# A change to a kernel

A Trainium2 kernel in raw Bass. Each change is traced through the code before it is run; then its result is given, and at the end why.

## The inputs

From the reference program:

~~~python
kernel_name = 'mk_hybrid_d1_jaxref_r4_de6e15'
~~~

The reference program's inputs, by name, type and shape:

~~~text
L0_attn_a_x: float32 [8, 512, 256]
L0_attn_a_ln1_g: float32 [256]
L0_attn_a_ln1_b: float32 [256]
L0_attn_a_ln2_g: float32 [256]
L0_attn_a_ln2_b: float32 [256]
L0_attn_a_rms_w: float32 [256]
L0_attn_a_in_proj_w: float32 [256, 512]
L0_attn_a_conv_w: float32 [256, 4]
L0_attn_a_conv_b: float32 [256]
L0_attn_a_x_proj_w: float32 [256, 96]
L0_attn_a_dt_proj_w: float32 [64, 256]
L0_attn_a_dt_proj_b: float32 [256]
L0_attn_a_A_log: float32 [256, 16]
L0_attn_a_D_param: float32 [256]
L0_attn_a_out_proj_w: float32 [256, 256]
L0_attn_a_ffn_w1: float32 [256, 1024]
L0_attn_a_ffn_b1: float32 [1024]
L0_attn_a_ffn_w2: float32 [1024, 256]
L0_attn_a_ffn_b2: float32 [256]
L0_attn_b_w_att_val: float32 [16, 16, 16]
L0_attn_b_wv_w: float32 [256, 256]
L0_attn_b_wv_b: float32 [256]
L0_attn_b_out_w: float32 [256, 256]
L0_attn_b_out_b: float32 [256]
L0_ffn_wf: float32 [256, 256]
L0_ffn_uf: float32 [256, 256]
L0_ffn_bf: float32 [256]
L0_ffn_wi: float32 [256, 256]
L0_ffn_ui: float32 [256, 256]
L0_ffn_bi: float32 [256]
L0_ffn_wc: float32 [256, 256]
L0_ffn_uc: float32 [256, 256]
L0_ffn_bc: float32 [256]
L0_ffn_wo: float32 [256, 256]
L0_ffn_uo: float32 [256, 256]
L0_ffn_bo: float32 [256]
L0_ffn_in_c: float32 [256]
~~~

## The kernel

This version passes the check below. Parts that the changes do not touch are left out, as marked.

~~~python
import numpy as np
import concourse.bass as bass
from concourse import mybir
from contextlib import ExitStack
F32 = mybir.dt.float32
BF16 = mybir.dt.bfloat16
ALU = mybir.AluOpType
ACT = mybir.ActivationFunctionType
AXIS = mybir.AxisListType
P = 128
D = 256
NB, L = 8, 512
NT = L // P
NF = D // P
NS = 16
SG = 4
EB = P // SG
NJ = D // EB
TAPS = 4
RANK = 64
HID = 4 * D
NH, HD = 16, 16
HU = NH // 2
VW = 32
EPS = 1e-5
VEC = {}
# ... lines 27 to 29 left out
NVEC = sum(w for _, w in VEC.values())
ROWS = ["ln1_g", "ln1_b", "ffn_b2", "bo"]
ATT_ROWS = ["wv_b", "out_b"]
OPS = {
# ... lines 34 to 41 left out
def marks(after):
    for mark in after:
        if isinstance(mark, list):
            yield from marks(mark)
        elif mark is not None:
            yield mark
def op(name, *operands, **modes):
    return name, operands, modes
def size(ap):
    return int(np.prod(ap.shape[1:]))
# ... lines 52 to 67 left out
    def __init__(self, queue, issues, after, sem, by):
        self.queue, self.issues, self.after, self.sem, self.by = queue, issues, after, sem, by
    def start(self):
        return max([self.queue.free] + [Queue.due.get(m, 0.0) for m in marks(self.after)])
# ... lines 72 to 96 left out
    def __init__(self, sem, slow=1.0, least=0.0):
        self.sem, self.count, self.passed, self.steps, self.least = sem, 0, {}, [], least
        self.free, self.slow = 0.0, slow
    def waits(self, after):
        need = {}
        for mark in marks(after):
            s, v = mark
            if v > self.passed.get(s, 0):
                need[s] = max(need.get(s, 0), v)
        return list(need.items())
    def do(self, issue, *after):
        return Step(self, [issue], after, self, 1)
    def quiet(self, issue, *after):
        return Step(self, [issue], after, None, 0)
    def group(self, issues, *after):
        return Step(self, issues, after, self, 1)
    def emit(self, eng):
        for need, issue, sem, by in self.steps:
            for s, v in need:
                eng.wait_ge(s, v)
            name, operands, modes = issue
            ins = OPS[name](eng)(*operands, **modes)
            if sem is not None:
                ins.then_inc(sem, by)
class Arrival:
    issued, free = 0.0, 0.0
    def __init__(self, sem):
        self.sem, self.count = sem, 0
    def load(self, queue, out, in_, *after):
        return Step(queue, [op("dma_start", out, in_)], after, self, 16)
class Ring:
    def __init__(self, items):
        self.items = [(x, None) for x in items]
    def take(self):
        return self.items.pop(0)
    def give(self, item, *marks):
        self.items.append((item, list(marks)))
WAIT = "wait"
def grab(ring):
    while not ring.items:
        yield WAIT
    return ring.take()
def until(there):
    while not there():
        yield WAIT
class Stream:
    def __init__(self, steps):
        self.steps, self.step, self.over, self.handicap = steps, WAIT, False, 0.0
    def go(self, mark=None):
        try:
            self.step = self.steps.send(mark)
        except StopIteration:
            self.over = True
# ... lines 150 to 168 left out
def build(nc, t_in, out):
    ctx = ExitStack()
    with ctx:
        sem = lambda name: ctx.enter_context(nc.semaphore(name))
        Queue.due, Arrival.issued, Arrival.free = {}, 0.0, 0.0
        pe, act, dve, sp = (Queue(sem(n)) for n in ("pe_done", "act_done", "dve_done", "sp_done"))
        pool = Queue(sem("pool_done"), 2.05, 950.0)
        arrive = lambda name: Arrival(sem(name))
        ARENA = 53180
        arena = ctx.enter_context(nc.sbuf_tensor("arena", [P, ARENA], F32))
# ... lines 179 to 193 left out
        psum = ctx.enter_context(nc.psum_tensor("psum", [P, 8, L], F32))
        bank = lambda i: psum[:, i, :]
        dram = lambda name, shape, dt: nc.dram_tensor(name, shape, dt, kind="Internal").ap()
# ... lines 197 to 199 left out
        part_dram = [dram(f"parts{i}", (2, 3, D, L), BF16) for i in range(2)]
# ... lines 201 to 220 left out
        row = lambda name: rows[:, ROWS.index(name), :]
        over_tiles = lambda r: r.unsqueeze(1).to_broadcast([P, NT, D])
# ... lines 223 to 232 left out
        xc = [sb(NF, L) for _ in range(2)]
# ... lines 234 to 243 left out
        dd_out = sb(NF, 2, L)
        NSLOT = 6
        ddb = sb(NSLOT, 2, L)
        bcb = [sb(2, 2, L) for _ in range(2)]
# ... lines 248 to 254 left out
        on = sb(NT, HU * HD)
# ... lines 256 to 267 left out
        cuo = sb(NT, D)
        x2 = [sb(NT, D) for _ in range(3)]
        x_ring = Ring([sb(NT * D) for _ in range(4)])
        tmp2 = Ring([sb(NT * D) for _ in range(3)])
# ... lines 272 to 274 left out
        parts = [sb(3, NF, L, dt=BF16) for _ in range(2)]
# ... lines 276 to 278 left out
        tok = lambda v: v.rearrange("p (t d) -> p t d", t=NT)
        feat = lambda v: v.rearrange("p (f t) -> p f t", f=NF)
        load = w_small.load
# ... lines 282 to 286 left out
        small_ready = load(sp, rows, t_in["rows"].partition_broadcast(P)).now()
# ... lines 288 to 306 left out
        def start_state(*after):
            z = pool.do(op("memset", c_state, 0.0), *after).now()
            for f in range(NF):
                z = pool.do(op("tensor_scalar", c_state[:, f, :], c_state[:, f, :], col("in_c", f), None, ALU.add), z, small_ready).now()
            return z
        def normalise(src, dst, ready, which, free=None):
            st, m, r = stats[which], mv[which], rstd[which]
            for t in range(NT):
                a = yield dve.do(op("bn_stats", st[:, t, :], src[:, t, :]), ready)
            for t in range(NT):
                b_ = yield dve.do(op("bn_aggr", m[:, t, :], st[:, t, :]), a)
            c = yield dve.do(op("tensor_scalar", r.unsqueeze(2), m[:, :, 1:2], EPS, None, ALU.add), b_)
            c = yield pool.do(op("tensor_tensor", r, r, neg_half, ALU.pow), c, minus_half)
            for t in range(NT):
                d_ = yield dve.do(op("tensor_scalar", dst[:, t, :], src[:, t, :], m[:, t, 0:1], r[:, t:t + 1],
                                                           ALU.subtract, ALU.mult), c, free)
            return d_
        def turn(src, f, ready, to, free):
            return pe.group([op("transpose", to[:, t * P:(t + 1) * P], src[:, t, f * P:(f + 1) * P], ident)
                             for t in range(NT)], ready, free, small_ready)
        def product(outs, *after):
            for o, terms in outs:
                for k, (l, r) in enumerate(terms):
                    issue = op("matmul", o, l, r, start=k == 0, stop=k == len(terms) - 1)
                    done = yield (pe.do if k == len(terms) - 1 else pe.quiet)(issue, *after)
            return done
        def halves(v):
            return v.rearrange("p (u d) -> p u d", u=2)
        def token_halves():
            return [slice(0, 2), slice(2, 4)]
        def token_product(ps, tiles, lhsT, rhs, *after):
            return product([(halves(ps)[:, t - tiles.start, :], [(lhsT[:, k, t * P:(t + 1) * P], rhs[:, k, :]) for k in range(NF)])
                            for t in range(tiles.start, tiles.stop)], *after)
        def gate_step(b, x_new, ready, x_give, banks, tmp, state, xwo_arrive, xwo_out):
# ... lines 341 to 360 left out
            for g, (fn, sc) in [(1, (ACT.Tanh, 0.5)), (2, (ACT.Tanh, 1.0)), (0, (ACT.Tanh, 0.5))]:
                gt, free = yield from grab(tmp)
                for f in range(NF):
                    ps, ps_free = yield from grab(banks)
                    w = slice(g * D + f * P, g * D + (f + 1) * P)
                    mm = yield from product([(ps, [(wx[:, k, w], feat(xrT)[:, k, :]) for k in range(NF)]
                                              + [(uh[:, k, w], c_state[:, k, :]) for k in range(NF)])],
                                            xrT_done, ps_free, gate_ready, state["c"])
                    bias = half_bias[:, 2 * g + f:2 * g + f + 1] if g < 2 else col("bc", f)
                    done = yield act.do(op("activation", feat(gt)[:, f, :], ps, fn, bias=bias, scale=sc), mm, free, made_bias)
                    banks.give(ps, done)
                gates.append((gt, done))
                if g == 2:
                    (gi, i_ok), (gc, c_ok) = gates
                    d_ = yield dve.do(op("scalar_tensor_tensor", feat(gi), feat(gi), 1.0, feat(gc), ALU.add, ALU.mult), i_ok, c_ok)
                    tmp.give(gc, d_)
            tmp.give(xrT, mm)
            gf, f_ok = gates[2]
            a = yield dve.do(op("scalar_tensor_tensor", feat(gf), feat(gf), 1.0, c_state, ALU.add, ALU.mult), f_ok, state["c"])
            s = yield dve.do(op("tensor_tensor", gf, gf, gi, ALU.add), a, d_)
            state["c"] = yield dve.do(op("tensor_scalar", c_state, feat(gf), 0.5, None, ALU.mult), s, mm)
            for gt in (gf, gi):
                tmp.give(gt, state["c"])
        y_banks = [bank(0), bank(1)]
        banks1 = Ring([bank(i) for i in range(2, 8)])
        zeros = pool.do(op("memset", c_state, 0.0)).now()
        cleared = [act.do(op("activation", x, c_state[:, 0, :], ACT.Copy), zeros).now() for x, _ in banks1.items]
        banks1.items = [(x, [m]) for (x, _), m in zip(banks1.items, cleared)]
        state = {"c": start_state(cleared), "sent": []}
        bc_sent, bc_in = [arrive(f"bc_out{i}") for i in range(2)], [arrive(f"bc_in{i}") for i in range(2)]
        dd_sent, dd_in = arrive("dd_out"), [arrive(f"dd_in{i}") for i in range(NSLOT)]
        x_sent = [arrive(f"x_sent{i}") for i in range(2)]
        xwo_sent = [arrive(f"xwo_sent{i}") for i in range(2)]
        S = {"xc": {}, "sz": {}, "xh": {}, "xb2": {}, "dd": {}, "bc": {}, "y_free": [None] * NF, "scans": 0, "yT": {}, "du": {}, "fed": [], "scanned": [], "z": {}, "xi": {}, "convs": 0, "dd_read": {},
             "bc_read": {}, "xi_free": None, "dbc_free": None, "dd_out_free": None, "xc_free": [None, None],
             "sz_free": [None, None], "xh_free": [None, None], "ddb_free": [None] * NSLOT, "bcb_free": [None, None],
             "x_sent": {}, "bc_src": {}, "dd_src": {}, "bcb_freed": [-1, -1],
             "dd_loads": 0, "dd_used": 0, "backs": 0, "back_loads": 0, "outs": 0, "x_back_free": None, "xh_read": {}, "xh_back_free": None, "gates": 0}
        xh_sent = [arrive(f"xh_sent{i}") for i in range(4)]
        back_in = arrive("back_in")
        def back_loads():
            for b in range(NB):
                yield from until(lambda: b in S["xh"] and S["backs"] == b)
                yield back_in.load(sp, x_back, t_in["x"][b].rearrange("(t p) d -> p t d", p=P), S["x_back_free"])
                S["x_back"] = yield back_in.load(sp, xh_back, xh_dram[b % 4].rearrange("t p d -> p t d"), S["xh"][b], S["xh_back_free"])
                S["xh_read"][b] = S["x_back"]
                S["back_loads"] = b + 1
        def x_fetches():
            for b in range(1, NB):
                yield from until(lambda: b - 1 in S["xh"])
                x_loads[b] = yield load_x(b, S["xh"][b - 1])
        def mamba_front(b):
            i = b % 2
            yield from until(lambda: b in x_loads)
            x_ok = x_loads[b]
            xn_ok = yield from normalise(x_front, x_front, x_ok, 0)
            h, f2 = yield from grab(tmp)
            h0_ok = yield from normalise(x_front, tok(h), xn_ok, 0, f2)
            hg_ok = yield pool.do(op("tensor_tensor", tok(h), tok(h), over_tiles(row("ln1_g")), ALU.mult), h0_ok, small_ready)
            h_ok = yield pool.do(op("tensor_tensor", tok(h), tok(h), over_tiles(row("ln1_b")), ALU.add), hg_ok)
            xh_ok = yield pool.do(op("tensor_tensor", x_front, x_front, tok(h), ALU.add), h_ok)
            S["xh"][b] = yield xh_sent[b % 4].load(sp, xh_dram[b % 4].rearrange("t p d -> p t d"), x_front, xh_ok, S["xh_read"].get(b - 4))
            mT, f3 = yield from grab(tmp)
            for t in range(NT):
                q = yield dve.do(op("tensor_tensor_reduce", out=tok(mT)[:, t, :], in0=tok(h)[:, t, :], in1=tok(h)[:, t, :],
                                    scale=1.0, scalar=0.0, op0=ALU.mult, op1=ALU.add,
                                    accum_out=rstd[0][:, t:t + 1]), h_ok, f3)
            q = yield dve.do(op("tensor_scalar", rstd[0], rstd[0], 1.0 / D, EPS, ALU.mult, ALU.add), q)
            q = yield pool.do(op("tensor_tensor", rstd[0], rstd[0], neg_half, ALU.pow), q)
            for t in range(NT):
                m_ok = yield dve.do(op("tensor_scalar", tok(h)[:, t, :], tok(h)[:, t, :], rstd[0][:, t:t + 1], None, ALU.mult),
                                    q, xh_ok)
            for f in range(NF):
                ps, pf = yield from grab(banks1)
                turned = yield turn(tok(h), f, m_ok, ps, pf)
                mT_ok = yield act.do(op("activation", feat(mT)[:, f, :], ps, ACT.Copy, scale=col("rms_w", f)), turned, q)
                banks1.give(ps, mT_ok)
            tmp.give(h, turned)
            for part in range(2):
                if part == 0:
                    yield from until(lambda: S["convs"] >= b)
                else:
                    yield from until(lambda: S["outs"] >= b - 1)
                for f in range(NF):
                    ps, pf = yield from grab(banks1)
                    mm = yield from product([(ps, [(w_in[:, k, part * D + f * P:part * D + (f + 1) * P], feat(mT)[:, k, :])
                                                   for k in range(NF)])], mT_ok, pf, mamba_ready)
                    if part == 0:
                        xi_ok = ok = yield act.do(op("activation", xi_pad[:, f, TAPS - 1:], ps, ACT.Copy), mm, S["xi_free"], zero_pad)
                    else:
                        z_ok = ok = yield act.do(op("activation", sz[i][:, f, :], ps, ACT.Copy, scale=0.5), mm, S["sz_free"][i])
                    banks1.give(ps, ok)
            tmp.give(mT, mm)
            S["z"][b], S["xi"][b] = z_ok, xi_ok
        def mamba_middle(b):
# ... lines 456 to 458 left out
            for f in range(NF):
                w = lambda k, f=f: conv_half[:, f * TAPS + k:f * TAPS + k + 1]
                c_ok = yield dve.do(op("tensor_scalar", feat(cv)[:, f, :], xi_pad[:, f, TAPS - 1:], w(TAPS - 1),
                                                                  conv_half[:, 8 + f:9 + f], ALU.mult, ALU.add), xi_ok, fc, made_conv)
                for k in range(TAPS - 1):
                    c_ok = yield dve.do(op("scalar_tensor_tensor", feat(cv)[:, f, :], xi_pad[:, f, k:k + L], w(k),
                                                                                  feat(cv)[:, f, :], ALU.mult, ALU.add), c_ok)
            S["xi_free"] = c_ok
            S["convs"] = b + 1
            th, tz = dd_out[:, :, 0, :], dd_out[:, :, 1, :]
            th_ok = yield act.do(op("activation", th, feat(cv), ACT.Tanh), c_ok, S["dd_out_free"])
            tz_ok = yield act.do(op("activation", tz, sz[i], ACT.Tanh), z_ok, S["dd_out_free"])
            xc_ok = yield dve.do(op("scalar_tensor_tensor", xc[i], th, 1.0, feat(cv), ALU.add, ALU.mult), th_ok, S["xc_free"][i])
            tmp_middle.give(cv, xc_ok)
            S["sz"][b] = yield dve.do(op("scalar_tensor_tensor", sz[i], tz, 1.0, sz[i], ALU.add, ALU.mult), tz_ok)
            ps, pf = yield from grab(banks1)
            nr = RANK + 2 * NS
            mm = yield from product([(ps[0:nr, :], [(w_xp[:, k, :], xc[i][:, k, :]) for k in range(NF)])], xc_ok, pf)
            dbc_ok = yield act.do(op("activation", dbc[0:nr, :], ps[0:nr, :], ACT.Copy), mm, S["dbc_free"])
            banks1.give(ps, dbc_ok)
            sent = yield bc_sent[i].load(sp, bc_dram[i], dbc[RANK:nr, :], dbc_ok, S["bc_read"].get(b - 2))
            src = bc_dram[i].rearrange("(c s q g) t -> s q c g t", c=2, s=SG, q=2)
            S["bc_src"][b] = (src, sent)
            v, fv = yield from grab(tmp_middle)
            for f in range(NF):
                ps, pf = yield from grab(banks1)
                mm = yield from product([(ps, [(w_dt[0:RANK, f * P:(f + 1) * P], dbc[0:RANK, :])])], dbc_ok, pf)
                v_ok = yield act.do(op("activation", feat(v)[:, f, :], ps, ACT.Identity, bias=col("dt_b", f)), mm, fv)
                banks1.give(ps, v_ok)
            S["dbc_free"] = [mm, sent]
            u, fu = yield from grab(tmp_middle)
            ln, w_ = dd_out[:, :, 0, :], dd_out[:, :, 1, :]
            a_ok = yield dve.do(op("scalar_tensor_tensor", u, v, -1.0, v, ALU.mult, ALU.min), v_ok, fu)
            u_ok = yield act.do(op("activation", u, u, ACT.Exp), a_ok)
            w_ok = yield dve.do(op("tensor_scalar", w_, feat(u), 1.0, -1.0, ALU.add, ALU.add), u_ok, S["sz"][b])
            ln_ok = yield act.do(op("activation", ln, feat(u), ACT.Ln, bias=1.0), u_ok, xc_ok)
            r_ok = yield dve.do(op("tensor_tensor", w_, feat(u), w_, ALU.subtract), w_ok)
            s_ok = yield dve.do(op("tensor_tensor", ln, ln, w_, ALU.add), r_ok, ln_ok)
            d_ok = yield dve.do(op("scalar_tensor_tensor", ln, feat(v), 0.0, ln, ALU.max, ALU.add), s_ok)
            tmp_middle.give(u, r_ok, ln_ok)
            tmp_middle.give(v, d_ok)
            S["du"][b] = du_ok = yield pool.do(op("tensor_tensor", dd_out[:, :, 1, :], dd_out[:, :, 0, :], xc[i], ALU.mult), d_ok)
            sent = yield dd_sent.load(sp, dd_dram[i].rearrange("(f p) c t -> p f c t", p=P), dd_out, d_ok, du_ok, S["dd_read"].get(b - 2))
            S["dd_out_free"] = sent
            S["dd_src"][b] = sent
        def bc_spread():
            for b in range(NB):
                for q in range(2):
                    yield from until(lambda: b in S["bc_src"] and S["bcb_freed"][q] == b - 1)
                    src, sent = S["bc_src"][b]
                    for s in range(SG):
                        got = yield bc_in[q].load(sp, bcb[q][s * EB:(s + 1) * EB], src[s, q].partition_broadcast(EB), sent,
                                                  S["bcb_free"][q])
                    S["bc"][b, q] = got
                    S["bc_read"].setdefault(b, []).append(got)
        def dd_spread():
            for n in range(NB * NJ):
                b, j, place = n // NJ, n % NJ, n % NSLOT
                yield from until(lambda: n < S["dd_used"] + NSLOT and b in S["dd_src"])
                for s in range(SG):
                    got = yield dd_in[place].load(sp, ddb[s * EB:(s + 1) * EB, place, :, :],
                                                  dd_dram[b % 2][j * EB:(j + 1) * EB], S["dd_src"][b], S["ddb_free"][place])
                S["dd"][b, j] = got
                S["dd_read"].setdefault(b, []).append(got)
        def scan_feed(b):
            for f in range(NF):
                for q in range(2):
                    for jj in range(NJ // NF):
                        j = f * (NJ // NF) + jj
                        place = (b * NJ + j) % NSLOT
                        yield from until(lambda: (b, j) in S["dd"] and (b, q) in S["bc"])
                        hb, fh = yield from grab(hb_ring)
                        bx_ok = yield pool.do(op("tensor_tensor", hb, ddb[:, place, 1:2, :].to_broadcast([P, 2, L]),
                                                 bcb[q][:, 0, :, :], ALU.mult), S["dd"][b, j], S["bc"][b, q], fh)
                        dA, fa = yield from grab(dA_ring)
                        for g in range(2):
                            ai = j * SG + 2 * q + g
                            dA_ok = yield act.do(op("activation", dA[:, g, :], ddb[:, place, 0, :], ACT.Exp,
                                                    scale=A_neg[:, ai:ai + 1]), S["dd"][b, j], fa, made_A)
                        if q == 1:
                            S["ddb_free"][place] = [dA_ok, bx_ok]
                            S["dd_used"] += 1
                        S["fed"].append((dA, dA_ok, hb, bx_ok))
        def mamba_scan(b):
            i = b % 2
            for f in range(NF):
                for q in range(2):
                    held = []
                    for jj in range(NJ // NF):
                        yield from until(lambda: S["fed"])
                        dA, dA_ok, hb, bx_ok = S["fed"].pop(0)
                        for g in range(2):
                            h_ok = yield dve.do(op("tensor_tensor_scan", hb[:, g, :], dA[:, g, :], hb[:, g, :], 0.0,
                                                   ALU.mult, ALU.add), dA_ok, bx_ok)
                        dA_ring.give(dA, h_ok)
                        hc_ok = yield dve.do(op("tensor_tensor", hb, hb, bcb[q][:, 1, :, :], ALU.mult), h_ok)
                        held.append((hb, hc_ok))
                    if f == NF - 1:
                        S["bcb_free"][q], S["bcb_freed"][q] = hc_ok, b
                    S["scanned"].append((b, f, q, held))
        def mamba_sum(b):
            i = b % 2
            for f in range(NF):
                for q in range(2):
                    yield from until(lambda: S["scanned"])
                    _, _, _, held = S["scanned"].pop(0)
                    y_ok = yield pe.group([op("matmul", y_banks[f][jj * EB:(jj + 1) * EB, :], sel, hb[:, g, :],
                                              start=(q == 0 and g == 0), stop=(q == 1 and g == 1))
                                           for g in range(2) for jj, (hb, _) in enumerate(held)],
                                          [m for _, m in held], S["y_free"][f], small_ready)
                    for hb, _ in held:
                        hb_ring.give(hb, y_ok)
                a = yield dve.do(op("scalar_tensor_tensor", xc[i][:, f, :], xc[i][:, f, :], col("D", f), y_banks[f],
                                    ALU.mult, ALU.add), y_ok, S["du"][b])
                S["y_free"][f] = a
                S["yT"][b] = yield dve.do(op("tensor_tensor", xc[i][:, f, :], xc[i][:, f, :], sz[i][:, f, :], ALU.mult), a)
            S["sz_free"][i] = S["yT"][b]
            S["scans"] = b + 1
        def mamba_back(b):
# ... lines 578 to 580 left out
            for tiles in token_halves():
                ps, pf = yield from grab(banks1)
                mm = yield from token_product(ps, tiles, xc[i], w_out, S["yT"][b], pf)
                x1_ok = yield dve.do(op("tensor_tensor", xh_back[:, tiles, :], halves(ps), xh_back[:, tiles, :], ALU.add), mm, loaded)
                banks1.give(ps, x1_ok)
            S["xc_free"][i] = mm
            S["outs"] = b + 1
            h2, f2 = yield from grab(tmp_back)
            h2_ok = yield from normalise(xh_back, tok(h2), x1_ok, 1, f2)
            xb2_ok = yield pool.do(op("tensor_tensor", x_back, x_back, over_tiles(row("ffn_b2")), ALU.add), loaded)
            s_ok = yield pool.do(op("tensor_tensor", x_back, x_back, xh_back, ALU.add), x1_ok, xb2_ok)
            S["xh_back_free"] = [s_ok, h2_ok]
            hT, f3 = yield from grab(tmp_back)
            for f in range(NF):
                ps, pf = yield from grab(banks1)
                turned = yield turn(tok(h2), f, h2_ok, ps, pf)
                hT_ok = yield act.do(op("activation", feat(hT)[:, f, :], ps, ACT.Identity, scale=col("ln2_g", f),
                                        bias=col("ln2_b", f)), turned, f3)
# ... lines 599 to 603 left out
            nh = HID // P
            r, fr = yield from grab(tmp_back)
            r_free = [fr, fr]
            def second(c, r_ok):
                for t in range(NT):
                    done = yield (pe.do if t == NT - 1 else pe.quiet)(
                        op("matmul", halves(acc[t // 2][0])[:, t % 2, :], feat(r)[:, c % 2, t * P:(t + 1) * P], w2[:, c, :],
                           start=(c == 0 and t % 2 == 0), stop=(c == nh - 1), skip_group_check=True), r_ok, acc[0][1], acc[1][1])
                r_free[c % 2] = done
# ... lines 613 to 624 left out
            for tiles, (ps, _) in zip(token_halves(), acc):
                x_ok = yield dve.do(op("tensor_tensor", x_back[:, tiles, :], halves(ps), x_back[:, tiles, :], ALU.add), mm2, s_ok)
                banks1.give(ps, x_ok)
            sent = yield x_sent[i].load(sp, x_dram[0][b].rearrange("t p d -> p t d"), x_back, x_ok)
            S["x_sent"][b] = sent
            S["x_new"] = x_ok
        def fronts():
            for b in range(NB):
                yield from mamba_front(b)
        def middles():
            for b in range(NB):
                yield from until(lambda: b in S["z"])
                yield from mamba_middle(b)
        def feeds():
            for b in range(NB):
                yield from scan_feed(b)
        def scans():
            for b in range(NB):
                yield from mamba_scan(b)
        def sums():
            for b in range(NB):
                yield from mamba_sum(b)
        def backs():
            for b in range(NB):
                yield from until(lambda: S["scans"] > b)
                yield from mamba_back(b)
                yield from until(lambda: S["backs"] > b)
        def gates():
            for b in range(NB):
                yield from until(lambda: b in S["x_sent"])
                def give(mark):
                    S["backs"], S["x_back_free"] = b + 1, [mark, S["x_sent"][b]]
                yield from gate_step(b, x_back, S["x_new"], give, banks1, tmp_gate, state, xwo_sent, xwo_dram[0])
                S["gates"] = b + 1
        def final_state(banks, *after):
            for tiles in token_halves():
                ps, pf = yield from grab(banks)
                mm = yield from token_product(ps, tiles, c_state, uo, state["c"], pf)
                done = yield dve.do(op("tensor_tensor", cuo[:, tiles, :], halves(ps),
                                       row("bo").unsqueeze(1).to_broadcast([P, 2, D]), ALU.add), mm, *after)
                banks.give(ps, done)
            state["cuo"], state["c_read"] = done, mm
        def first_final_state():
            yield from until(lambda: S["gates"] == NB and early)
            yield from final_state(banks1, early)
        qk_rows = {"q": [0, 0, 1, 1, 0, 2], "k": [0, 1, 0, 1, 2, 0]}
        nrow = 6 * HD
        NU = 2 * NB
        x2_in, xwo_in = [arrive(f"x2_in{i}") for i in range(2)], [arrive(f"xwo_in{i}") for i in range(2)]
        part_sent = [arrive(f"part_sent{i}") for i in range(2)]
        qk_in = [arrive(f"qk_in{i}") for i in range(3)]
        nm_sent, nm_in = arrive("max_sent"), [arrive(f"max_in{i}") for i in range(3)]
        x3_sent = [arrive(f"x3_sent{i}") for i in range(2)]
        xwo2_sent = [arrive(f"xwo2_sent{i}") for i in range(2)]
        first_sent = state["sent"]
        early = []
        everything = []
        T = {"x2": {}, "x2_free": [early] * 3, "parts_free": [early, early], "v": {}, "v_free": [early] * 2,
             "qk_free": [early] * 3, "qk": {}, "part": {}, "part_read": {}, "nm": {}, "nm_free": everything,
             "nm_read": {}, "ot_free": [everything] * 2, "on_free": everything, "oT_free": everything, "mx_free": [everything] * 2,
             "x3": {}, "x_sent": {}, "rden_free": everything, "x_loaded": {}, "ready": {}, "out_loaded": {},
             "v_used": 0, "scored": [], "shifted": [], "weights": [], "ots": [], "exps": 0, "gates": 0, "ends": 0}
        def counts(queues, arrivals):
            return [(x.sem, x.count) for x in queues] + [(a.sem, a.count) for a in arrivals]
        def prepare():
            yield from until(lambda: S["scans"] == NB)
            early.extend(counts([act, dve, pool, pe], [*x_in, *xh_sent, dd_sent, *dd_in, *bc_sent, *bc_in]))
            T["y_banks"] = list(early)
            yield w_att.load(sp, w_v, kn(t_in["w_v"]), early)
            yield w_att.load(sp, att_rows, t_in["att_rows"].partition_broadcast(P), early)
            yield w_att.load(sp, w_o, kn(t_in["w_o"]), early)
            T["ready"]["w"] = yield w_att.load(sp, w_q, t_in["w_q"].rearrange("p (f m) -> p f m", f=NF), early)
            for i in range(2):
                v_set = yield pool.do(op("memset", v_sb[i], 0.0), early)
                T["ready"]["v"] = yield pool.do(op("memset", v_sb[i][:, :, :, HD:HD + 1], 1.0), v_set)
            for i in range(3):
                T["ready"]["ones"] = yield dve.do(op("memset", kp[i][nrow:nrow + 3], 1.0), early)
        def x2_fetches(first, last):
            yield from until(lambda: early)
            for b in range(first, last):
                xs, fs = yield from grab(x_ring)
                xw, fw = yield from grab(x_ring)
                xs_ok = yield x2_in[b % 2].load(sp, tok(xs), x_dram[0][b].rearrange("t p d -> p t d"), fs, early, S["x_sent"][b])
                xw_ok = yield xwo_in[b % 2].load(sp, tok(xw), xwo_dram[0][b].rearrange("t p d -> p t d"), fw, early, first_sent[b])
                T["x_loaded"][b] = xs, xs_ok, xw, xw_ok
        weave(fronts(), backs(), dd_spread(), gates(), feeds(), scans(), sums(), middles(),
              x2_fetches(0, 2), first_final_state(), bc_spread(), x_fetches(), back_loads(), prepare())
        everything.extend(counts([act, dve, pool, pe], [*x_sent, *xwo_sent]))
        state["sent"] = []
        cuo_ok = state["cuo"]
        att_ready, v_set, k_ones = T["ready"]["w"], T["ready"]["v"], T["ready"]["ones"]
        max_banks, st_banks, pv_banks, banks2 = (Ring([]) for _ in range(4))
        max_banks.items = [(x, T["y_banks"]) for x in y_banks]
        banks2.items, st_banks.items, pv_banks.items = banks1.items[0:3], banks1.items[3:5], banks1.items[5:6]
        p_ring.items = [(x, everything) for x, _ in p_ring.items]
        tmp2.items = [(x, early) for x, _ in tmp2.items]
        tmp3.items = [(x, everything) for x, _ in tmp3.items]
        def second_start():
            z = yield pool.do(op("memset", c_state, 0.0), state["c_read"])
            for f in range(NF):
                z = yield pool.do(op("tensor_scalar", c_state[:, f, :], c_state[:, f, :], col("in_c", f), None, ALU.add), z)
            state["c"], T["started"] = z, True
        def attend_front(b):
            i, i3 = b % 2, b % 3
            yield from until(lambda: b in T["x_loaded"])
            xs, xs_ok, xw, xw_ok = T["x_loaded"][b]
            a = yield pool.do(op("tensor_tensor", tok(xw), tok(xw), cuo, ALU.add), xw_ok, cuo_ok)
            a = yield act.do(op("activation", xw, xw, ACT.Tanh), a)
            x2_ok = yield pool.do(op("tensor_tensor", x2[i3], tok(xs), tok(xw), ALU.add), a, xs_ok, T["x2_free"][i3])
            x_ring.give(xs, x2_ok)
            x_ring.give(xw, x2_ok)
            xa, fa = yield from grab(tmp2)
            xa_ok = yield from normalise(x2[i3], tok(xa), x2_ok, 0, fa)
            T["x2"][b] = yield pool.do(op("tensor_tensor", x2[i3], x2[i3], over_tiles(att_rows[:, 1, :]), ALU.add), xa_ok, att_ready)
            xaT, fx = yield from grab(tmp2)
            for f in range(NF):
                ps, pf = yield from grab(banks2)
                turned = yield turn(tok(xa), f, xa_ok, ps, pf)
                k_ok = yield dve.do(op("tensor_copy", feat(xaT)[:, f, :], ps), turned, fx)
                banks2.give(ps, k_ok)
            tmp2.give(xa, turned)
            q, fq = yield from grab(tmp2)
            for f in range(NF):
                ps, pf = yield from grab(banks2)
                mm = yield from product([(ps, [(w_q[:, f, :], feat(xaT)[:, f, :])])], k_ok, pf, att_ready)
                q_ok = yield act.do(op("activation", feat(q)[:, f, :], ps, ACT.Copy), mm, fq)
                banks2.give(ps, q_ok)
            for tiles in token_halves():
                ps, pf = yield from grab(banks2)
                mm = yield from token_product(ps, tiles, feat(xaT), w_v, k_ok, pf)
                for t in range(tiles.start, tiles.stop):
                    v_ok = yield dve.do(op("tensor_tensor", v_sb[i][:, t, :, 0:HD],
                                           halves(ps)[:, t - tiles.start, :].rearrange("p (h e) -> p h e", e=HD),
                                           att_rows[:, 0, :].rearrange("p (h e) -> p h e", e=HD), ALU.add),
                                        mm, att_ready, v_set, T["v_free"][i])
                banks2.give(ps, v_ok)
            T["v"][b] = v_ok
            for n, (src, ok) in enumerate([(q, q_ok), (xaT, k_ok)]):
                pt = parts[n]
                r, fr = yield from grab(tmp2)
                a = yield dve.do(op("tensor_copy", pt[:, 0, :, :], feat(src)), ok, T["parts_free"][n])
                a = yield pool.do(op("tensor_tensor", feat(r), feat(src), pt[:, 0, :, :], ALU.subtract), a, fr)
                a = yield dve.do(op("tensor_copy", pt[:, 1, :, :], feat(r)), a)
                a = yield pool.do(op("tensor_tensor", pt[:, 2, :, :], feat(r), pt[:, 1, :, :], ALU.subtract), a)
                tmp2.give(r, a)
                tmp2.give(src, a, mm)
                sent = None
                for c in range(3):
                    sent = yield part_sent[i].load(sp, part_dram[i][n, c].rearrange("(f p) t -> p f t", p=P), pt[:, c], a, T["part_read"].get(b - 2))
                T["parts_free"][n] = sent
            T["part"][b] = sent
        def fetches():
            for u in range(NU):
                yield from until(lambda: u // 2 in T["part"] and u < T["exps"] + 3)
                b, f, s = u // 2, u % 2, u % 3
                for n, (name, dst) in enumerate([("q", qp[s]), ("k", kp[s])]):
                    for r, c in enumerate(qk_rows[name]):
                        got = yield qk_in[s].load(sp, dst[r * HD:(r + 1) * HD],
                                                  part_dram[b % 2][n, c, f * P:(f + 1) * P, :].rearrange("(h e) t -> e h t", e=HD),
                                                  T["part"][b], T["qk_free"][s])
                T["qk"][u] = got
                if f == 1:
                    T["part_read"][b] = [T["qk"][u - 1], got]
        def attend_scores(u):
            s = u % 3
            for h in range(HU):
                for t in range(NT):
                    ps, pf = yield from grab(max_banks)
                    mm = yield from product([(ps, [(qp[s][0:nrow, h, t * P:(t + 1) * P], kp[s][0:nrow, h, :])])], T["qk"][u], pf)
                    T["scored"].append((ps, mm))
        def attend_max(u):
            s, m = u % 3, mx[u % 2]
            for n in range(HU * NT):
                yield from until(lambda: T["scored"])
                ps, mm = T["scored"].pop(0)
                m_ok = yield dve.do(op("tensor_reduce", m[:, n:n + 1], ps, AXIS.X, ALU.max), mm, T["mx_free"][u % 2])
                max_banks.give(ps, m_ok)
            ps, pf = yield from grab(max_banks)
            n = HU * NT
            turned = yield pe.do(op("transpose", ps[0:n, 0:P], m, ident), m_ok, pf)
            T["mx_free"][u % 2] = turned
            a = yield dve.do(op("tensor_scalar", nm[0:n, :], ps[0:n, 0:P], -1.0, None, ALU.mult), turned, T["nm_free"])
            max_banks.give(ps, a)
            for c in range(3):
                a = yield dve.do(op("tensor_copy", nm_parts[0:n, c, :], nm[0:n, :]), a, T["nm_free"])
                if c < 2:
                    a = yield dve.do(op("tensor_tensor", nm[0:n, :], nm[0:n, :], nm_parts[0:n, c, :], ALU.subtract), a)
            sent = yield nm_sent.load(sp, max_dram[u % 2].rearrange("c r t -> r c t"), nm_parts[0:n], a, T["nm_read"].get(u - 2))
            T["nm_free"] = sent
            T["nm"][u] = yield nm_in[s].load(sp, qp[s][nrow:nrow + 3, :, :], max_dram[u % 2].rearrange("c (h r) t -> c h (r t)", h=HU), sent)
            T["nm_read"][u] = T["nm"][u]
        def attend_exp(u):
            s = u % 3
            for q in range(2):
                for kt in range(NT):
                    held = []
                    for h in range(q * 4, q * 4 + 4):
                        st, sf = yield from grab(st_banks)
                        mm = yield from product([(st, [(kp[s][0:nrow + 3, h, kt * P:(kt + 1) * P], qp[s][0:nrow + 3, h, :])])],
                                                T["nm"][u], T["qk"][u], k_ones, sf)
                        T["shifted"].append((st, mm))
            T["qk_free"][s] = mm
            T["exps"] = u + 1
        def attend_exp2(u):
            for n in range(2 * NT):
                held = []
                for _ in range(4):
                    yield from until(lambda: T["shifted"])
                    st, mm = T["shifted"].pop(0)
                    pt, pf = yield from grab(p_ring)
                    p_ok = yield act.do(op("activation", pt, st, ACT.Exp, scale=HD ** -0.5), mm, pf)
                    st_banks.give(st, p_ok)
                    held.append((pt, p_ok))
                T["weights"].append(held)
# ... lines 839 to 857 left out
        def attend_end(u):
# ... lines 859 to 861 left out
            for tiles in token_halves():
# ... lines 863 to 868 left out
                for t in range(tiles.start, tiles.stop):
                    on_ok = yield dve.do(op("tensor_tensor", on[:, t, :].rearrange("p (h e) -> p h e", e=HD),
                                            p5[:, t - tiles.start, :, 0:HD],
                                            rden[:, t, :].unsqueeze(2).to_broadcast([P, HU, HD]), ALU.mult), r_ok, T["on_free"])
                banks2.give(ps, on_ok)
            T["ot_free"][u % 2] = turned
# ... lines 875 to 877 left out
            T["on_free"] = turned
            oT_ok = yield act.do(op("activation", oT[:, f, :], ps, ACT.Copy), turned, T["oT_free"] if f == 0 else None)
            banks2.give(ps, oT_ok)
            if f == 0:
                T["oT_half"] = oT_ok
                return
            i3 = b % 3
            for tiles in token_halves():
                ps, pf = yield from grab(banks2)
                mm = yield from token_product(ps, tiles, oT, w_o, oT_ok, T["oT_half"], pf)
                x3_ok = yield dve.do(op("tensor_tensor", x2[i3][:, tiles, :], halves(ps), x2[i3][:, tiles, :], ALU.add), mm, T["x2"][b])
                banks2.give(ps, x3_ok)
            T["oT_free"] = mm
            T["x3"][b] = x3_ok
            T["x_sent"][b] = yield x3_sent[b % 2].load(sp, x_dram[1][b].rearrange("t p d -> p t d"), x2[i3], x3_ok)
        def second_gate(b):
            def give(mark):
                T["x2_free"][b % 3] = [mark, T["x_sent"][b]]
            yield from gate_step(b, x2[b % 3], T["x3"][b], give, banks2, tmp3, state, xwo2_sent, xwo_dram[1])
        def attend_fronts():
            for b in range(NB):
                yield from until(lambda: T["v_used"] >= b - 1 and T["gates"] >= b - 2)
                yield from attend_front(b)
        def attend_all_scores():
            for u in range(NU):
                yield from until(lambda: u in T["qk"])
                yield from attend_scores(u)
        def attend_maxes():
            for u in range(NU):
                yield from attend_max(u)
        def attend_exps():
            for u in range(NU):
                yield from until(lambda: u in T["nm"])
                yield from attend_exp(u)
        def attend_exps2():
            for u in range(NU):
                yield from attend_exp2(u)
        def attend_all_values():
            for u in range(NU):
                yield from until(lambda: T["ends"] >= u - 1)
                yield from attend_values(u)
        def attend_ends():
            for u in range(NU):
                yield from until(lambda: T["ots"])
                yield from attend_end(u)
                T["ends"] = u + 1
        def second_gates():
            for b in range(NB):
                yield from until(lambda: b in T["x3"] and "started" in T)
                yield from second_gate(b)
                T["gates"] = b + 1
        out_sent = [arrive(f"out_sent{i}") for i in range(2)]
        out_in = [arrive(f"out_in{i}") for i in range(NB)]
        def out_fetches():
            yield from until(lambda: T["ends"] == NU)
            over = counts([act, dve, pool, pe], [*part_sent, *qk_in, *nm_in])
            for b in range(NB):
                yield from until(lambda: len(state["sent"]) > b)
                yield out_in[b].load(sp, out_x[b], x_dram[1][b].rearrange("t p d -> p t d"), over, T["x_sent"][b])
                T["out_loaded"][b] = yield out_in[b].load(sp, out_xwo[b], xwo_dram[1][b].rearrange("t p d -> p t d"), over,
                                                          state["sent"][b])
        def out_step(b):
            loaded = T["out_loaded"][b]
            a = yield (pool if b % 3 == 2 else dve).do(op("tensor_tensor", out_xwo[b], out_xwo[b], cuo, ALU.add), loaded, state["cuo"])
            a = yield act.do(op("activation", out_xwo[b], out_xwo[b], ACT.Tanh), a)
            a = yield dve.do(op("tensor_tensor", out_x[b], out_x[b], out_xwo[b], ALU.add), a)
            yield out_sent[b % 2].load(sp, out[b].rearrange("(t p) d -> p t d", p=P), out_x[b], a)
# ... lines 945 to 947 left out
        weave(*(out_step(b) for b in range(NB)))
        finals = [(a.sem, a.count) for a in [*out_sent, *xh_sent, *x_sent, *xwo_sent, dd_sent, *bc_sent, *x3_sent, *xwo2_sent, nm_sent, *part_sent]]
        block = ctx.enter_context(nc.Block())
        @block.sync
        def _(e):
            sp.emit(e)
            for s, v in sp.waits(finals):
                e.wait_ge(s, v)
        @block.scalar
        def _(e):
            act.emit(e)
        @block.vector
        def _(e):
            dve.emit(e)
        @block.gpsimd
        def _(e):
            pool.emit(e)
        @block.tensor
        def _(e):
            pe.emit(e)
def kernel(**inputs):
# ... lines 969 to 986 left out
    sel = np.tile(np.eye(EB, dtype=np.float32), (SG, 1))
# ... lines 988 to 997 left out
    for name, v in arrays.items():
        feed[f"{name}_dram"] = np.ascontiguousarray(v)
        t_in[name] = nc.dram_tensor(f"{name}_dram", v.shape, F32, kind="ExternalInput").ap()
    out = nc.dram_tensor("out_dram", (NB, L, D), F32, kind="ExternalOutput").ap()
# ... lines 1002 to 1005 left out
~~~

## The check

Each version is built for the chip and then run in the instruction-level simulator with its race detector on. The run must end, and the outputs must be finite and agree with the reference within bounds. A version can fail by a data race, a semaphore race, a deadlock, NaN or inf, wrong values, a read of memory that it has not written, or a refusal by the build. The simulator fills memory that was never written with NaN and refuses most reads of bytes that still belong to an earlier tile.

## Change 1, to the kernel above

~~~diff
--- before.py
+++ after.py
@@ -416,8 +416,9 @@
             xn_ok = yield from normalise(x_front, x_front, x_ok, 0)
             h, f2 = yield from grab(tmp)
             h0_ok = yield from normalise(x_front, tok(h), xn_ok, 0, f2)
-            hg_ok = yield pool.do(op("tensor_tensor", tok(h), tok(h), over_tiles(row("ln1_g")), ALU.mult), h0_ok, small_ready)
-            h_ok = yield pool.do(op("tensor_tensor", tok(h), tok(h), over_tiles(row("ln1_b")), ALU.add), hg_ok)
+            front_engine = dve if b == 0 else pool
+            hg_ok = yield front_engine.do(op("tensor_tensor", tok(h), tok(h), over_tiles(row("ln1_g")), ALU.mult), h0_ok, small_ready)
+            h_ok = yield front_engine.do(op("tensor_tensor", tok(h), tok(h), over_tiles(row("ln1_b")), ALU.add), hg_ok)
             xh_ok = yield pool.do(op("tensor_tensor", x_front, x_front, tok(h), ALU.add), h_ok)
             S["xh"][b] = yield xh_sent[b % 4].load(sp, xh_dram[b % 4].rearrange("t p d -> p t d"), x_front, xh_ok, S["xh_read"].get(b - 4))
             mT, f3 = yield from grab(tmp)
@@ -497,7 +498,7 @@
             d_ok = yield dve.do(op("scalar_tensor_tensor", ln, feat(v), 0.0, ln, ALU.max, ALU.add), s_ok)
             tmp_middle.give(u, r_ok, ln_ok)
             tmp_middle.give(v, d_ok)
-            S["du"][b] = du_ok = yield pool.do(op("tensor_tensor", dd_out[:, :, 1, :], dd_out[:, :, 0, :], xc[i], ALU.mult), d_ok)
+            S["du"][b] = du_ok = yield (dve if b == 0 else pool).do(op("tensor_tensor", dd_out[:, :, 1, :], dd_out[:, :, 0, :], xc[i], ALU.mult), d_ok)
             sent = yield dd_sent.load(sp, dd_dram[i].rearrange("(f p) c t -> p f c t", p=P), dd_out, d_ok, du_ok, S["dd_read"].get(b - 2))
             S["dd_out_free"] = sent
             S["dd_src"][b] = sent
@@ -551,10 +552,11 @@
                             h_ok = yield dve.do(op("tensor_tensor_scan", hb[:, g, :], dA[:, g, :], hb[:, g, :], 0.0,
                                                    ALU.mult, ALU.add), dA_ok, bx_ok)
                         dA_ring.give(dA, h_ok)
-                        hc_ok = yield dve.do(op("tensor_tensor", hb, hb, bcb[q][:, 1, :, :], ALU.mult), h_ok)
+                        hc_ok = yield (pool if jj == 0 and q == 1 else dve).do(
+                            op("tensor_tensor", hb, hb, bcb[q][:, 1, :, :], ALU.mult), h_ok)
                         held.append((hb, hc_ok))
                     if f == NF - 1:
-                        S["bcb_free"][q], S["bcb_freed"][q] = hc_ok, b
+                        S["bcb_free"][q], S["bcb_freed"][q] = [m for _, m in held], b
                     S["scanned"].append((b, f, q, held))
         def mamba_sum(b):
             i = b % 2
@@ -726,11 +728,12 @@
             state["c"], T["started"] = z, True
         def attend_front(b):
             i, i3 = b % 2, b % 3
+            front_engine = dve if b == 0 else pool
             yield from until(lambda: b in T["x_loaded"])
             xs, xs_ok, xw, xw_ok = T["x_loaded"][b]
-            a = yield pool.do(op("tensor_tensor", tok(xw), tok(xw), cuo, ALU.add), xw_ok, cuo_ok)
+            a = yield front_engine.do(op("tensor_tensor", tok(xw), tok(xw), cuo, ALU.add), xw_ok, cuo_ok)
             a = yield act.do(op("activation", xw, xw, ACT.Tanh), a)
-            x2_ok = yield pool.do(op("tensor_tensor", x2[i3], tok(xs), tok(xw), ALU.add), a, xs_ok, T["x2_free"][i3])
+            x2_ok = yield front_engine.do(op("tensor_tensor", x2[i3], tok(xs), tok(xw), ALU.add), a, xs_ok, T["x2_free"][i3])
             x_ring.give(xs, x2_ok)
             x_ring.give(xw, x2_ok)
             xa, fa = yield from grab(tmp2)
@@ -749,6 +752,21 @@
                 mm = yield from product([(ps, [(w_q[:, f, :], feat(xaT)[:, f, :])])], k_ok, pf, att_ready)
                 q_ok = yield act.do(op("activation", feat(q)[:, f, :], ps, ACT.Copy), mm, fq)
                 banks2.give(ps, q_ok)
+            for n, src, ok in [(1, xaT, k_ok), (0, q, q_ok)]:
+                pt = parts[n]
+                def send(c, ok):
+                    return part_sent[i].load(sp, part_dram[i][n, c].rearrange("(f p) t -> p f t", p=P), pt[:, c], ok, T["part_read"].get(b - 2))
+                r, fr = yield from grab(tmp2)
+                a = yield dve.do(op("tensor_copy", pt[:, 0, :, :], feat(src)), ok, T["parts_free"][n])
+                yield send(0, a)
+                a = yield front_engine.do(op("tensor_tensor", feat(r), feat(src), pt[:, 0, :, :], ALU.subtract), a, fr)
+                a = yield dve.do(op("tensor_copy", pt[:, 1, :, :], feat(r)), a)
+                yield send(1, a)
+                a = yield front_engine.do(op("tensor_tensor", pt[:, 2, :, :], feat(r), pt[:, 1, :, :], ALU.subtract), a)
+                T["parts_free"][n] = yield send(2, a)
+                tmp2.give(r, a)
+            tmp2.give(q, a)
+            T["part"][b] = T["parts_free"][0]
             for tiles in token_halves():
                 ps, pf = yield from grab(banks2)
                 mm = yield from token_product(ps, tiles, feat(xaT), w_v, k_ok, pf)
@@ -759,20 +777,7 @@
                                         mm, att_ready, v_set, T["v_free"][i])
                 banks2.give(ps, v_ok)
             T["v"][b] = v_ok
-            for n, (src, ok) in enumerate([(q, q_ok), (xaT, k_ok)]):
-                pt = parts[n]
-                r, fr = yield from grab(tmp2)
-                a = yield dve.do(op("tensor_copy", pt[:, 0, :, :], feat(src)), ok, T["parts_free"][n])
-                a = yield pool.do(op("tensor_tensor", feat(r), feat(src), pt[:, 0, :, :], ALU.subtract), a, fr)
-                a = yield dve.do(op("tensor_copy", pt[:, 1, :, :], feat(r)), a)
-                a = yield pool.do(op("tensor_tensor", pt[:, 2, :, :], feat(r), pt[:, 1, :, :], ALU.subtract), a)
-                tmp2.give(r, a)
-                tmp2.give(src, a, mm)
-                sent = None
-                for c in range(3):
-                    sent = yield part_sent[i].load(sp, part_dram[i][n, c].rearrange("(f p) t -> p f t", p=P), pt[:, c], a, T["part_read"].get(b - 2))
-                T["parts_free"][n] = sent
-            T["part"][b] = sent
+            tmp2.give(xaT, a, mm)
         def fetches():
             for u in range(NU):
                 yield from until(lambda: u // 2 in T["part"] and u < T["exps"] + 3)
@@ -905,6 +910,7 @@
         def attend_maxes():
             for u in range(NU):
                 yield from attend_max(u)
+            st_banks.items += max_banks.items
         def attend_exps():
             for u in range(NU):
                 yield from until(lambda: u in T["nm"])
~~~

### Trace

1. The hunks, in diff order:
- `mamba_front`: at b == 0 the two `ln1` ops on `tok(h)` move from `pool` to `dve`.
- `mamba_middle`: at b == 0 the `du` product into `dd_out[:, :, 1, :]` moves to `dve`.
- `mamba_scan`: for jj == 0 and q == 1, `hb *= bcb[q][:, 1]` moves to `pool`; `S["bcb_free"][q]` becomes a list of marks.
- `attend_front`: at b == 0 the `cuo` add and the `x2` add move to `dve`. The split into `parts` moves ahead of the V product, in order n = 1, 0, with one send per piece, and its subtracts use `front_engine`.
- Buffers `q`, `r`, `xaT` of `tmp2` get new give points, and `T["part"][b]` is set before `T["v"][b]`.
- `attend_maxes`: after all units, `max_banks.items` (banks 0 and 1) are appended to `st_banks.items`.

2. `mamba_front`, b = 0. The DVE multiply waits `h0_ok, small_ready`; the DVE add waits `hg_ok`. A same-engine dependency needs a semaphore according to the Trainium skill's VectorE page, and the explicit mark supplies it. The Pool op `xh_ok` waits `h_ok`, now a DVE count. Does that cover `x_front`, written by `normalise` on DVE? Yes, since `h_ok` is a later DVE count on a FIFO engine. `m_ok`, which overwrites `h`, still waits `xh_ok`. The operand `over_tiles(...)` is a broadcast SBUF input, legal on DVE.

3. `du`, b = 0. The DVE product waits `d_ok`. The half it overwrites, `w_`, was last read by the `s_ok` op, which precedes `d_ok`. The send waits `d_ok, du_ok`, and `mamba_sum` waits `S["du"][b]` before it rewrites `xc[i]`. Both accept a mark from any queue, so the dependency is kept.

4. `mamba_scan`. First trip with q = 1, jj = 0: two DVE scans give `h_ok`, then Pool multiplies `hb` in place, waiting `h_ok`. Has Pool seen the arrival of `bcb[1]`? Its own `bx_ok` op for this `hb` waited `S["bc"][b, q]`, and the DVE scan waited `bx_ok`; the chain closes. The op is elementwise on 128 partitions, so each Q7 core reads only its own 16 partitions. `dA_ring.give(dA, h_ok)` concerns only the scans, which are still on DVE.

5. Readers of that `hb`: the `pe.group` waits `[m for _, m in held]`, which holds the Pool mark and the DVE marks. `hb_ring.give(hb, y_ok)` follows the matmuls.

6. Reuse of `bcb[1]`. On f = 1, `held` has four entries (NJ = 8, NF = 2): one Pool mark and three DVE marks. Pool's f = 0 read is earlier on the Pool queue, hence covered by the later Pool count; DVE likewise. `marks` flattens nested lists, so `bc_in[q].load(..., S["bcb_free"][q])` waits on both engines. With the old single `hc_ok` (jj = 3, DVE) the Pool read would have been uncovered; the list closes it.

7. Can Pool and DVE wait on each other for ever? A step's wait takes only marks returned by steps already yielded, so the new Pool wait on `h_ok` points backward in the printed yields, and `h_ok` points back to `bx_ok`. No cycle arises from these lines. `weave` is left out.

8. `attend_front`, b = 0. The DVE add waits `xw_ok, cuo_ok`; ACT waits it; the DVE `x2` add waits ACT, `xs_ok` and `T["x2_free"][0]`. `normalise` waits `x2_ok`; the Pool bias add waits `xa_ok`. All accesses are ordered.

9. `tmp2`, three buffers A, B, C. At b = 0 xa = A and xaT = B; A returns with `turned`; q = C; r = A. After n = 1, A returns with `a`; n = 0 takes A again with that mark in `fr`. Then A and C return, and B returns after the V product. At most three are live, so no grab starves.
- `give(q, a)`: its readers, the DVE copy and the first subtract, precede `a`.
- `give(xaT, a, mm)`: `a` is now n = 0's last subtract. n = 1's reads are earlier on the same engine or its predecessors, and `mm` is the last V matmul, a later PE count than the Q product. Covered.

10. `parts`. The first copy waits `T["parts_free"][n]`. `pt[:, 1]` and `pt[:, 2]` are written only after that copy, through `a`. `send(0)`, `send(1)` and `send(2)` each wait their writer. The closure reads `n` and `pt` within the same iteration, so late binding is harmless. DVE writes bf16 from fp32 minus bf16 at b = 0, all in SBUF, which is a legal tensor_tensor.

11. `part_sent[0]` counts 16 to 48 for n = 1, then 64 to 96 for n = 0. `T["part"][0]` = 96, so the fetch of both q and k waits for all six loads. For b = 2, `part_sent[0]` runs from 96 to 192; those sends wait `T["part_read"][0]`, and the fetches behind that already waited 96.

12. Is 48 sound for `parts_free[1]` while later sends share the semaphore? The Trainium skill's DMA page warns that two DMAs in flight on one semaphore can fill a count early, so on silicon the intermediate value is weak. The earlier version had the same intermediate 48, then for `parts[0]`; the exchange moves it to `parts[1]`. In time, DVE reaches b = 1's copy only after a normalise, transposes and a Q projection, by which point the b = 0 sends have had long to land. How the detector treats such a partial count cannot be derived from the code, so some risk remains. `parts_free[0]` now waits for the full 96.

13. The order of `T["part"]` before `T["v"]`: could `attend_values` look up `T["v"][b]` too early? It is left out. By the printed streams, weights need the fetches, 32 scores, maxima, a DRAM round trip and exponentials first, while V needs only eight output tiles already fed by `xaT`. An early lookup looks remote.

14. `attend_maxes` end. After u = 15, every score bank was popped and given, and the transpose bank was given with DVE mark `a`; so both banks are in the ring with their readers' marks. `attend_scores` has issued all units by then, since the maxima consumed them. `+=` extends the same list that `grab(st_banks)` polls. PE's new matmul waits `sf`, a DVE reader mark, and then ACT reads and gives. Each `product` starts with `start=True`. Lines 945 to 947, which could use `max_banks` again, are left out; no printed line does.

15. Weighing: no printed line leaves an access unordered. The riskiest new access is Pool's read of `bcb[1]` against its reload, closed by `[m for _, m in held], b`. The remaining doubt is the partial count 48 of step 12 and the unseen `attend_values`. The forecast is a pass.

Verdict before the run: it passes the check (chance of passing: 82 in 100).

### Result

The version failed with a semaphore race.

~~~text
SemaphoreRace: DVE (I-5369) waits for semaphore $136 part_sent0 >= 48, which can be met by SP (I-688) (incremented it to 16), SP (I-690) (incremented it to 32), SP (I-692) (incremented it to 48) and also by SP (I-694) (incremented it to 64), SP (I-696) (incremented it to 80), SP (I-698) (incremented it to 96): on hardware the wait may pass after either.
~~~

## Trying a fix

Step 12 found this fault: DVE's `part_sent0 >= 48` is `T["parts_free"][1]`, counted by SP's I-688, I-690 and I-692. The `n = 0` sends I-694, I-696 and I-698, ordered after neither, add 64 to 96. Both buffers therefore need the full mark; `part_sent1` repeats the slip.

~~~diff
--- before.py
+++ after.py
@@ -767,5 +767,5 @@
                 tmp2.give(r, a)
             tmp2.give(q, a)
-            T["part"][b] = T["parts_free"][0]
+            T["part"][b] = T["parts_free"][1] = T["parts_free"][0]
             for tiles in token_halves():
                 ps, pf = yield from grab(banks2)
~~~

The next batch's copy into `parts[1]` waits for all six sends, 96 on the first use. Later increments of `part_sent0` come at `b = 2` and follow `T["part_read"][0]`, whose fetches waited for 96. All the waited sends are issued earlier, so no cycle arises. The scheduler may order steps differently, and the race may have hidden a fault behind the left-out lines, which is the remaining risk. Chance of passing: 87 in 100.

The patched version passed the check.

The pass confirms that the full mark, reused for `T["parts_free"][1]`, removes the reported race without a new deadlock; it was not run on a chip. The patch cures the fault, and all of the change stays. It gives up an overlap: the next copy into `parts[1]` now also waits for the `n = 0` sends, which read only `parts[0]`. A separate semaphore for each `n` in `send`, with the marks of both in `T["part"][b]`, would keep that overlap.

## Why change 1 failed

The rule comes from the check's message and from the Trainium skill's DMA page: a count vouches for a given set of DMAs only if no other increment can fill it. Increments ordered after the wait, or after those it counted, are safe. On a chip, `n = 0` increments may fill the count while an `n = 1` send still reads `parts[1]`. Before the change, DVE reductions fed by fetches behind the full count likely preceded the next batch's copy.

The trace in hindsight. Step 12 found the intermediate count for `parts[1]` and the later sends on the same semaphore, and cited the right warning, then let it go. It argued that "the b = 0 sends have had long to land". Elapsed work on DVE is no order: no printed wait in b = 1's front, ahead of that copy, follows from the 96. The step also counts "a Q projection" ahead of that copy, but for n = 1 the copy waits for `k_ok` and `T["parts_free"][1]`, and neither follows b = 1's Q product or its `q_ok`. It also took comfort in "The earlier version had the same intermediate 48", without asking what stood before that wait on DVE, although the hunk moved the copies ahead of the V product and swapped the order of n.

The remark that the detector's treatment "cannot be derived from the code" closed the step too early: the stated check lists a semaphore race, so a count with two possible sources weighed against a pass. The wait sources in `send` show that n = 0's increments need nothing from DVE's wait. Step 15's "no printed line leaves an access unordered" therefore contradicts step 12. Apart from the fault, step 13 miscounts: V needs four output tiles, made by eight matmuls, not "eight output tiles".

To carry over. When a change reorders or splits DMAs that share a semaphore, check every wait on a count below the total. Find what orders each later increment after that wait or after the increments it counts, or what has already made the waiting engine follow the full count; time spent on other work is no such order.
